# A change to a kernel

A Trainium2 kernel in raw Bass. Each change is traced through the code before it is run; then its result is given, and at the end why.

## The inputs

The reference program's inputs, by name, type and shape:

~~~text
x: float32 [32, 256, 128]
adj: float32 [32, 256, 256]
L0_gnn_w_se: float32 [3, 128]
L0_gnn_b_se: float32 [3]
L0_gnn_conv1_w: float32 [128, 128, 1]
L0_gnn_bn1_g: float32 [128]
L0_gnn_bn1_b: float32 [128]
L0_gnn_bn1_m: float32 [128]
L0_gnn_bn1_v: float32 [128]
L0_gnn_conv2_w: float32 [128, 128, 17]
L0_gnn_bn2_g: float32 [128]
L0_gnn_bn2_b: float32 [128]
L0_gnn_bn2_m: float32 [128]
L0_gnn_bn2_v: float32 [128]
L0_gnn_w_msg: float32 [128, 128]
L0_gnn_b_msg: float32 [128]
L0_gnn_w_ih: float32 [384, 256]
L0_gnn_b_ih: float32 [384]
L0_gnn_w_hh: float32 [384, 128]
L0_gnn_b_hh: float32 [384]
L0_ffn_gate_w: float32 [128, 16]
L0_ffn_gate_b: float32 [16]
L0_ffn_w1: float32 [16, 128, 256]
L0_ffn_w2: float32 [16, 128, 256]
L0_ffn_w3: float32 [16, 256, 128]
L1_gnn_W_t: float32 [128, 128]
L1_gnn_b_t: float32 [128]
L1_gnn_W_h: float32 [128, 128]
L1_gnn_theta: float32 [128, 128]
L1_ffn_gate_w: float32 [128, 8]
L1_ffn_gate_b: float32 [8]
L1_ffn_w1: float32 [8, 128, 512]
L1_ffn_b1: float32 [8, 512]
L1_ffn_w2: float32 [8, 512, 128]
L1_ffn_b2: float32 [8, 128]
L2_gnn_W_rel: float32 [128, 128]
L2_gnn_b_rel: float32 [128]
L2_gnn_W_root: float32 [128, 128]
L2_gnn_ln_gamma: float32 [128]
L2_gnn_ln_beta: float32 [128]
L2_ffn_W_fx: float32 [512, 128]
L2_ffn_b_fx: float32 [512]
L2_ffn_W_x: float32 [512, 128]
L2_ffn_b_x: float32 [512]
L2_ffn_W_slice: float32 [64, 64]
L2_ffn_b_slice: float32 [64]
L2_ffn_temperature: float32 [1, 8, 1, 1]
L2_ffn_hy_in_w: float32 [1168, 512]
L2_ffn_hy_conv_w: float32 [640, 3]
L2_ffn_hy_conv_b: float32 [640]
L2_ffn_hy_dt_bias: float32 [8]
L2_ffn_hy_A_log: float32 [8]
L2_ffn_hy_D: float32 [8]
L2_ffn_hy_fcD_w: float32 [8, 512]
L2_ffn_hy_norm_w: float32 [512]
L2_ffn_hy_out_w: float32 [512, 512]
L2_ffn_out_w: float32 [128, 512]
L2_ffn_out_b: float32 [128]
L3_gnn_Wq: float32 [128, 128]
L3_gnn_Wk: float32 [128, 128]
L3_gnn_Wv: float32 [128, 128]
L3_gnn_Wo: float32 [128, 128]
L3_gnn_bo: float32 [128]
L3_ffn_ln1_w: float32 [128]
L3_ffn_ln2_w: float32 [128]
L3_ffn_wq: float32 [128, 128]
L3_ffn_wk: float32 [64, 128]
L3_ffn_wv: float32 [64, 128]
L3_ffn_wo: float32 [128, 128]
L3_ffn_router_w: float32 [8, 128]
L3_ffn_w1: float32 [8, 341, 128]
L3_ffn_w2: float32 [8, 128, 341]
L3_ffn_w3: float32 [8, 341, 128]
~~~

## The kernel

This version passes the check below. Parts that the changes do not touch are left out, as marked.

~~~python
from contextlib import ExitStack
import numpy as np
import concourse.bass as bass
from concourse import mybir
F32 = mybir.dt.float32
F32R = mybir.dt.float32r
BF16 = mybir.dt.bfloat16
I32 = mybir.dt.int32
U32 = mybir.dt.uint32
ALU = mybir.AluOpType
ACT = mybir.ActivationFunctionType
AX = mybir.AxisListType
ds = bass.ds
P = 128
D = 128
# ... lines 16 to 18 left out
TT = TURN // P
# ... lines 20 to 36 left out
        self.at, self.cols = {}, 0
# ... lines 38 to 94 left out
def mean_variance(v, c, sem):
# ... lines 96 to 98 left out
    then(v, v.tensor_tensor(c.between[:], even[:, :, 1], odd[:, :, 1], ALU.subtract), sem, 1)
# ... lines 100 to 104 left out
def mean_square(v, out, mv, sem, turn, done):
    then(v, v.tensor_tensor(out[:], mv[:, :, 0], mv[:, :, 0], ALU.mult), sem, turn + 1)
    v.scalar_tensor_tensor(out[:], out[:], RMS_EPS, mv[:, :, 1], ALU.add, ALU.add).then_inc(done, 1)
def wait_past(eng, sem, value):
    if not isinstance(value, int) or value > 0:
        eng.wait_ge(sem, value)
def counted(eng, value):
    return value if isinstance(value, int) else eng.to_reg(value)
def tiles4(ap):
    return ap.rearrange("p (k d) -> p k d", k=TT)
def phase_gnn0(nc, c):
# ... lines 116 to 121 left out
    with ExitStack() as ctx:
        def sb(name, shape):
            return ctx.enter_context(nc.sbuf_tensor("g0_" + name, shape, F32))
        def sem(name):
            return c.sem("g0_" + name)
        h = sb("h", [P, TT, D])
        hT = [sb(f"hT{i}", [P, TURN]) for i in range(2)]
        def sbr(name, shape):
            return ctx.enter_context(nc.sbuf_tensor("g0_" + name, shape, F32R))
# ... lines 131 to 144 left out
        B = c.bank
# ... lines 146 to 162 left out
        with nc.Block() as block:
# ... lines 164 to 187 left out
            def _(v):
# ... lines 189 to 196 left out
                v.tensor_tensor(taps_lo[:], conv2, taps_hi[:], ALU.subtract).then_inc(taps_split, 1)
# ... lines 198 to 212 left out
                v.tensor_tensor(bnc[:, 1:4:2], bn[:, :, 1], bnc[:, 4:6], ALU.subtract).then_inc(consts, 1)
                normalise(v, c, 0, h).then_inc(h_ready, 1)
                route.vector_begin(v)
                def residual(t):
                    v.wait_ge(out_ps, t + 1)
                    then(v, v.tensor_tensor(c.xs[:], c.X[:, ds(t * TT, TT), :], tiles4(B[0][:]), ALU.add),
                         x_done, t + 1)
                    finish_rows(v, c, t).then_inc(route.rows_in, 1)
                def turn(t, par, first, last):
# ... lines 222 to 228 left out
                    v.tensor_tensor(cpad_lo[:, :, CONV_PAD:CONV_PAD + NODES], c1[:],
                                    cpad_hi[:, :, CONV_PAD:CONV_PAD + NODES], ALU.subtract).then_inc(c1_lo_ready, 1)
# ... lines 231 to 236 left out
                    then(v, v.tensor_tensor(msg[:], tiles4(B[3][:]), w["b_msg"][:, None, :].broadcast_to([P, TT, D]),
# ... lines 238 to 288 left out
            def _(a):
                def evac_hT(t, par):
                    a.wait_ge(hT_ps, t + 1)
                    a.activation(hT[par][:], B[0][:], ACT.Copy).then_inc(hT_ready, 1)
                a.wait_ge(consts, 2)
                evac_hT(0, 0)
                def turn(t, par, first, last):
# ... lines 296 to 320 left out
                    a.activation(nmp[:], B[3][:], ACT.Copy).then_inc(nmp_ready, 1)
# ... lines 322 to 336 left out
            def _(pe):
# ... lines 338 to 349 left out
                def turn(t, par, first, last):
# ... lines 351 to 408 left out
                    for gate, done in ((0, r_ps), (2, n_ps), (1, z_ps)):
                        mm(B[5 + gate][:], w_ih[:, 0, gate, :], xconv[:], start=False, stop=True).then_inc(done, 1)
# ... lines 411 to 449 left out
def moe_state(nc, c, name, m, r, ctx):
    def sb(n, shape, dt=F32):
        return ctx.enter_context(nc.sbuf_tensor(f"{name}_{n}", shape, dt))
    r.gate = [sb(f"gate{k}", [P, TILES]) for k in range(m.top)]
    r.used = sb("used", [P, m.count])
# ... lines 455 to 460 left out
class Route:
    def __init__(self, nc, c, name, r, ctx, rows_bank, logits_bank, rank_bank, in_phase=True):
# ... lines 463 to 469 left out
        def sb(n, shape, dt=F32):
            return ctx.enter_context(nc.sbuf_tensor(f"{name}_r_{n}", shape, dt))
        def sem(n):
            return c.sem(f"{name}_r_{n}")
# ... lines 474 to 501 left out
    def of_tiles(self, bank):
        return bank[:, 0:TT * self.m.count].rearrange("p (k e) -> p k e", k=TT)
    def vector_begin(self, v):
        v.wait_ge(self.c.w_ready[self.name], 16)
        v.memset(self.r.used[:], 0.0)
# ... lines 507 to 511 left out
        v.tensor_copy(self.r.used[0:1, :], self.w["base"][0:1, :])
        v.memset(self.r.pad[:, D:D + 1], NOWHERE).then_inc(self.zeroed, 1)
    def vector_stats(self, v, t, now):
        c, at = self.c, ds(t * TT, TT)
# ... lines 516 to 521 left out
        v.tensor_tensor(self.between[:], even[:, :, 1], odd[:, :, 1], ALU.subtract).then_inc(self.merged, 1)
# ... lines 523 to 540 left out
    def vector_first(self, v, t, par, now):
# ... lines 542 to 550 left out
        v.tensor_tensor(self.logits[:], self.left[:], self.tiles_(self.key), ALU.subtract).then_inc(self.shifted, 1)
# ... lines 552 to 554 left out
        first = self.h[par][:, :, D + 1]
# ... lines 556 to 584 left out
        at = ds(t * TT, TT)
# ... lines 586 to 602 left out
    def vector_places(self, v, t, par, now):
# ... lines 604 to 606 left out
        v.tensor_tensor(r.used[:], r.used[:], self.by_expert[:], ALU.add).then_inc(self.used_ready, 1)
# ... lines 608 to 633 left out
    def pool_dispatch(self, g, t, par):
        done = counted(g, t + 1)
        g.wait_ge(self.zeroed, 2)
        g.wait_ge(self.slots_ready, done)
        g.wait_ge(self.h_ready, done)
# ... lines 639 to 643 left out
        for par in range(2):
            g.wait_ge(self.scattered[par], 16 * TT * self.m.top * (TURNS // 2))
    def scalar_rows(self, a, t, par):
        a.wait_ge(self.shift_ready, t + 1)
        for k in range(TT):
            row, out = self.src[:, ds(t * TT + k, 1), :], self.h[par][:, k:k + 1, 0:D]
            if "ln2" in self.w:
                ins = a.activation(out, row, ACT.Copy, scale=self.rstd[:, k:k + 1])
# ... lines 652 to 654 left out
    def scalar_hT(self, a, t):
        a.wait_ge(self.hT_ps, t + 1)
        wait_past(a, self.logits_ps, t)
        if "ln2" in self.w:
            a.activation(self.hT[:], self.rows_bank[:], ACT.Copy, scale=self.w["ln2"]).then_inc(self.hT_ready, 1)
        else:
            a.activation(self.hT[:], self.rows_bank[:], ACT.Copy).then_inc(self.hT_ready, 1)
# ... lines 662 to 688 left out
    def tensor_rank(self, pe, t):
# ... lines 690 to 699 left out
        pe.matmul(rank, r.ones[:], self.experts_(r.used), start=False, stop=True).then_inc(self.rank_ps, 1)
def moe_table(nc, c, name, m, w, r):
    E, B = m.count, c.bank
    with ExitStack() as ctx:
        def sb(n, shape, dt=F32):
            return ctx.enter_context(nc.sbuf_tensor(f"{name}_t_{n}", shape, dt))
        def sem(n):
            return c.sem(f"{name}_t_{n}")
# ... lines 708 to 711 left out
        expert, number, first, limit, past, local = (sb(n, [P, 2]) for n in "expert number first limit past local".split())
# ... lines 713 to 719 left out
        with nc.Block() as block:
            @block.tensor
            def _(pe):
                pe.matmul(B[0][:, 0:E], r.ones[:], r.used[:], start=True, stop=True).then_inc(count_ps, 1)
# ... lines 724 to 734 left out
            def _(v):
                n = 0
                def done(ins):
# ... lines 738 to 742 left out
                done(v.tensor_tensor(count[:], B[0][:, 0:E], w["base"], ALU.subtract))
                done(v.tensor_scalar(count_i[:], count[:], float(P - 1), None, ALU.add))
                done(v.tensor_scalar(whole_i[:], count_i[:], 2 ** 32 - P, None, ALU.bitwise_and))
                v.tensor_copy(room[:], whole_i[:])
                done(v.tensor_copy(ends[0][:], whole_i[:]))
                at, far = 0, 1
                while far < E:
                    v.tensor_copy(ends[1 - at][:, 0:far], ends[at][:, 0:far])
                    done(v.tensor_tensor(ends[1 - at][:, far:], ends[at][:, far:], ends[at][:, 0:E - far], ALU.add))
                    at, far = 1 - at, far * 2
                done(v.tensor_tensor(passed[:], both(ends[at][:]), wide(w["tile_row"]), ALU.is_le))
                v.tensor_reduce(number[:], passed[:], AX.X, ALU.add)
                done(v.tensor_tensor(part[:], passed[:], both(room[:]), ALU.mult))
                v.tensor_scalar(expert[:], number[:], float(E - 1), None, ALU.min)
                v.tensor_scalar(past[:], number[:], float(E), float(TOKENS), ALU.is_ge, ALU.mult)
                done(v.tensor_reduce(first[:], part[:], AX.X, ALU.add))
                v.tensor_scalar(number[:], expert[:], -1.0, float(E), ALU.mult, ALU.add)
                done(v.tensor_tensor(local[:], w["tile_row"], first[:], ALU.subtract))
                v.tensor_tensor(local[:], local[:], past[:], ALU.add)
                done(v.tensor_tensor(passed[:], both(w["order"]), wide(number[:]), ALU.is_equal))
                done(v.tensor_tensor(part[:], passed[:], both(count[:]), ALU.mult))
                done(v.tensor_reduce(limit[:], part[:], AX.X, ALU.add))
                done(v.tensor_tensor(local[:], local[:], limit[:], ALU.min))
                done(v.scalar_tensor_tensor(local[:], expert[:], float(REGION), local[:], ALU.mult, ALU.add))
# ... lines 767 to 774 left out
                done(v.tensor_copy(packed[:], four[:, :, 3]))
                for k in (2, 1, 0):
                    done(v.scalar_tensor_tensor(packed[:], packed[:], float(E), four[:, :, k], ALU.mult, ALU.add))
                v.tensor_copy(r.experts[:], packed[:])
def moe_experts(nc, c, name, m, w, r):
    E, NCH, B = m.count, m.chunks, c.bank
# ... lines 781 to 786 left out
    with ExitStack() as ctx:
        def sb(n, shape, dt=F32):
            return ctx.enter_context(nc.sbuf_tensor(f"{name}_e_{n}", shape, dt))
        def sem(n):
            return c.sem(f"{name}_e_{n}")
# ... lines 792 to 814 left out
        with nc.Block() as block:
# ... lines 816 to 826 left out
            def _(g):
                def scatter(q, par, first, last):
                    done = counted(g, q + 1)
                    g.wait_ge(filled, 1)
                    g.wait_ge(y_ready, done)
# ... lines 832 to 886 left out
            def _(a):
                def evac_xT(q, par):
                    a.wait_ge(xT_ps, q + 1)
                    wait_past(a, h_ps, (q - 1) * Q)
                    if "ln2" in w:
                        a.activation(xT[par][:], B[0][:], ACT.Copy, scale=w["ln2"]).then_inc(xT_ready, 1)
                    else:
                        a.activation(xT[par][:], B[0][:], ACT.Copy).then_inc(xT_ready, 1)
                evac_xT(0, 0)
                def evac_hidT(q, par, k):
# ... lines 897 to 899 left out
                    a.activation(hidT[k % 2][:], B[5][:, 0:NCH * P], ACT.Copy if m.gated else ACT.Relu).then_inc(hidT_ready, 1)
# ... lines 901 to 959 left out
                        first_product(q, par, k, now[k])
                        if k == 0 and not last:
                            to_features(q + 1, 1 - par)
                        if not (first and k < LAG_T):
                            transpose_hidden(*unit_before(q, par, k, LAG_T))
                        if not (first and k < LAG_Y):
                            second_product(*unit_before(q, par, k, LAG_Y), now[k - LAG_Y] if k >= LAG_Y else before[k - LAG_Y])
                every_turn(pe, quad, QUADS)
                before = quad_experts(pe, QUADS - 1)
                for k in range(LAG_Y):
                    if k < LAG_T:
                        transpose_hidden(*unit_before(QUADS, 0, k, LAG_T))
                    second_product(*unit_before(QUADS, 0, k, LAG_Y), before[k - LAG_Y])
def moe_combine(nc, c, name, m, w, r):
    ends = name == c.order[-1]
    with ExitStack() as ctx:
        def sb(n, shape, dt=F32):
            return ctx.enter_context(nc.sbuf_tensor(f"{name}_c_{n}", shape, dt))
        def sem(n):
            return c.sem(f"{name}_c_{n}")
        y = [[sb(f"y{i}{k}", [P, TT, D]) for k in range(m.top)] for i in range(2)]
        loaded = [sem(f"loaded{i}") for i in range(2)]
        weighted, summed, used = sem("weighted"), sem("summed"), sem("used")
        if m.capacity:
            finite, instead, lowest = (sb(n, [P, TT, D]) for n in ("finite", "instead", "lowest"))
            nan_fix = sem("nan_fix")
        with nc.Block() as block:
            @block.sync
            def _(sp):
                def store(t):
                    rows_ = ds(t * TT, TT)
                    sp.dma_start(c.out_tiles[:, rows_, :], c.X[:, rows_, :]).then_inc(c.x_out, 16)
                def load(t, par, first, last):
                    wait_past(sp, used, t - 1)
                    for k in range(m.top):
                        sp.dma_start(y[par][k][:], c.y_turns[k * TURNS + t]).then_inc(loaded[par], 16)
                    if ends and not (isinstance(t, int) and t < 2):
                        store(t - 2)
                every_turn(sp, load)
                if ends:
                    for t in (TURNS - 2, TURNS - 1):
                        sp.wait_ge(used, t + 1)
                        store(t)
            @block.vector
            def _(v):
                def turn(t, par, first, last):
                    rows_ = ds(t * TT, TT)
                    v.wait_ge(weighted, t + 1)
                    acc = y[par][0]
                    if m.capacity:
                        v.tensor_scalar(instead[:], acc[:], FLT_MAX, 1e4, ALU.is_gt, ALU.mult)
                        v.tensor_scalar(lowest[:], acc[:], -FLT_MAX, -1e4, ALU.is_lt, ALU.mult)
                        v.tensor_scalar(finite[:], acc[:], 0.0, 0.0, ALU.mult, ALU.is_equal).then_inc(nan_fix, 1)
                        v.wait_ge(nan_fix, t * 3 + 1)
                        then(v, v.tensor_tensor(instead[:], instead[:], lowest[:], ALU.add), nan_fix, t * 3 + 2)
                        hold(v, c)
                        then(v, v.copy_predicated(instead[:], finite[:].bitcast(I32), acc[:]), nan_fix, t * 3 + 3)
                        acc = instead
                    else:
                        for k in range(TT):
                            ins = v.scalar_tensor_tensor(acc[:, k, :], y[par][1][:, k, :], r.gate[1][:, ds(t * TT + k, 1)],
                                                         acc[:, k, :], ALU.mult, ALU.add)
                        then(v, ins, summed, t + 1)
                    then(v, v.tensor_tensor(c.X[:, rows_, :], c.X[:, rows_, :], acc[:], ALU.add), used, t + 1)
                    if not ends:
                        for k in range(TT):
                            at = ds(t * TT + k, 1)
                            v.bn_stats(c.ST[:, at, :], c.X[:, at, :])
                every_turn(v, turn)
            @block.scalar
            def _(a):
                def turn(t, par, first, last):
                    a.wait_ge(loaded[par], 8 * m.top * (t - par) + 16 * m.top)
                    for k in range(TT):
                        ins = a.activation(y[par][0][:, k, :], y[par][0][:, k, :], ACT.Copy, scale=r.gate[0][:, ds(t * TT + k, 1)])
                    ins.then_inc(weighted, 1)
                every_turn(a, turn)
LAYOUT["gnn1"] = Layout(theta=(P, D), w_t=(P, D), w_h=(P, D), b_t=(P, D))
def phase_gnn1(nc, c):
    L = LAYOUT["gnn1"]
# ... lines 1040 to 1046 stand in the diff
            return ctx.enter_context(nc.sbuf_tensor(f"g1_{n}", shape, dt))
        def sem(n):
            return c.sem(f"g1_{n}")
        h = sb("h", [P, TT, D])
        hT = [sb(f"hT{i}", [P, TURN]) for i in range(2)]
        adj = [sb(f"adj{i}", [P, 4, NODES]) for i in range(2)]
        one, ones, differ, fused = sb("one", [P, 1]), sb("ones", [P, P]), sb("differ", [P, P]), sb("fused", [P, 3, D])
# ... lines 1054 to 1059 stand in the diff
        one_ready, differ_ready, fused_ps, fused_ready = sem("one_ready"), sem("differ_ready"), sem("fused_ps"), sem("fused_ready")
# ... lines 1061 to 1068 stand in the diff
            @block.sync
            def _(sp):
                def load(t, par, first, last):
                    wait_past(sp, agg_ps, t - 1)
                    sp.dma_start(adj[par][:], c.adjT[t]).then_inc(adj_ready[par], 16)
                every_turn(sp, load)
            @block.gpsimd
            def _(g):
                def degree_norm(t, par):
                    g.wait_ge(deg_ready, t + 1)
                    g.tensor_tensor(norm[par][:], deg[:], c.minus_half[:, 0:TT], ALU.pow).then_inc(norm_ready, 1)
                route.pool_begin(g)
                degree_norm(0, 0)
                def turn(t, par, first, last):
                    if not first:
                        route.pool_rstd(g, t - 1)
                    if not last:
                        degree_norm(t + 1, 1 - par)
                    if not first and not (isinstance(t, int) and t == 1):
                        route.pool_dispatch(g, t - 2, par)
                every_turn(g, turn)
                route.pool_rstd(g, TURNS - 1)
                route.pool_dispatch(g, TURNS - 2, 0)
                route.pool_dispatch(g, TURNS - 1, 1)
                route.pool_end(g)
            @block.vector
            def _(v):
                v.memset(h[:, :, D - 1:D], 1.0)
                v.memset(ones[:], 1.0)
                then(v, v.memset(one[:], 1.0), one_ready, 1)
                then(v, v.tensor_scalar(ones[:], ones[:], last_row, None, ALU.mult), one_ready, 2)
                v.tensor_tensor(differ[:], c.ident[:], ones[:], ALU.subtract).then_inc(differ_ready, 1)
                v.wait_ge(fused_ps, 1)
                weights = B[5][:, 0:3 * D].rearrange("p (k d) -> p k d", k=3)
                v.tensor_copy(fused[:, 0, :], weights[:, 0, :])
                v.tensor_copy(fused[:, 2, :], weights[:, 2, :])
                v.scalar_tensor_tensor(fused[:, 1, :], w["b_t"], last_row, weights[:, 1, :], ALU.mult, ALU.add).then_inc(fused_ready, 1)
                def degrees(t):
                    v.wait_ge(deg_ps, t + 1)
                    wait_past(v, norm_ready, t)
                    v.tensor_scalar(deg[:], B[7][:, 0:TT], 1e-6, None, ALU.add).then_inc(deg_ready, 1)
                degrees(0)
                route.vector_begin(v)
# ... lines 1112 to 1118 stand in the diff
                    if not first and not second:
                        route.vector_places(v, t - 2, par, counted(v, t - 1))
# ... lines 1121 to 1136 stand in the diff
                        route.vector_first(v, t - 1, 1 - par, before)
                        route.vector_chosen(v, t - 1, before)
                    v.wait_ge(exp_ready, now)
                    v.scalar_tensor_tensor(c.X[:, rows_, :], ex[:], 1.0, c.X[:, rows_, :], ALU.min, ALU.add).then_inc(x_sum, 1)
                    v.wait_ge(x_sum, 2 * t + 1)
                    v.scalar_tensor_tensor(c.X[:, rows_, :], pos[:], -1.0, c.X[:, rows_, :], ALU.add, ALU.add).then_inc(x_sum, 1)
                    v.wait_ge(x_sum, 2 * t + 2)
                    for k in range(TT):
                        at = ds(t * TT + k, 1)
                        ins = v.bn_stats(c.ST[:, at, :], c.X[:, at, :])
                    ins.then_inc(route.rows_in, 1)
                    if not first:
                        route.vector_gates(v, t - 1, before)
                every_turn(v, turn)
                route.vector_stats(v, TURNS - 1, TURNS)
                route.vector_places(v, TURNS - 2, 0, TURNS - 1)
                route.vector_shift(v, TURNS - 1, 1, TURNS)
                route.vector_first(v, TURNS - 1, 1, TURNS)
                route.vector_chosen(v, TURNS - 1, TURNS)
                route.vector_gates(v, TURNS - 1, TURNS)
                route.vector_places(v, TURNS - 1, 1, TURNS)
            @block.scalar
            def _(a):
                def rows_h(t):
                    wait_past(a, hT_ps, t)
                    for k in range(TT):
                        at = ds(t * TT + k, 1)
                        ins = a.activation(h[:, k:k + 1, 0:D - 1], c.X[:, at, 0:D - 1], ACT.Identity, bias=c.shift[:, at], scale=c.rstd[:, at])
                    ins.then_inc(h_ready, 1)
                def evac_hT(t, par):
                    a.wait_ge(hT_ps, t + 1)
                    a.activation(hT[par][:], B[0][:], ACT.Copy).then_inc(hT_ready, 1)
                def front(t, par):
                    a.wait_ge(gate_ps, t + 1)
                    a.activation(gate[par][:], tiles4(B[2][:]), ACT.Tanh, scale=0.5).then_inc(gate_ready, 1)
                    a.wait_ge(norm_ready, t + 1)
                    a.wait_ge(f_ps, t + 1)
# ... lines 1174 to 1179 stand in the diff
                front(0, 0)
                def turn(t, par, first, last):
                    if not last:
                        evac_hT(t + 1, 1 - par)
                    if not first:
                        route.scalar_rows(a, t - 1, 1 - par)
                    a.wait_ge(mixed_ready, t + 1)
                    wait_past(a, x_sum, 2 * t)
                    a.activation(ex[:], mixed[par][:], ACT.Exp)
                    a.activation(pos[:], mixed[par][:], ACT.Relu).then_inc(exp_ready, 1)
                    if not last:
                        front(t + 1, 1 - par)
                    if not first:
                        route.scalar_hT(a, t - 1)
                        route.scalar_exp(a, t - 1)
                    if not (isinstance(t, int) and t >= TURNS - 2):
                        rows_h(t + 2)
                every_turn(a, turn)
                route.scalar_rows(a, TURNS - 1, 1)
                route.scalar_hT(a, TURNS - 1)
                route.scalar_exp(a, TURNS - 1)
            @block.tensor
            def _(pe):
                mm = pe.matmul
                def to_features(t):
                    pe.wait_ge(h_ready, t + 1)
                    wait_past(pe, hT_ready, t)
                    for k in range(TT):
                        ins = pe.transpose(B[0][:, k * P:(k + 1) * P], h[:, k, :], c.ident[:])
                    ins.then_inc(hT_ps, 1)
                def degrees(t, par):
                    pe.wait_ge(adj_ready[par], 8 * (t - par) + 16)
                    wait_past(pe, deg_ready, t)
                    for k in range(TT):
                        g, n = k // 2, k % 2
                        for m in range(2):
                            ins = mm(B[7][:, k:k + 1], adj[par][:, 2 * g + m, n * P:(n + 1) * P], one[:],
                                     start=(m == 0), stop=(m == 1))
# ... lines 1218 to 1226 stand in the diff
                pe.wait_ge(differ_ready, 1)
                mm(B[5][:, 0:3 * D], differ[:], W[:, 0:3 * D], start=True, stop=True).then_inc(fused_ps, 1)
                degrees(0, 0)
                to_features(0)
                pe.wait_ge(fused_ready, 1)
                front(0, 0)
                def turn(t, par, first, last):
                    if not last:
                        to_features(t + 1)
                        degrees(t + 1, 1 - par)
                    pe.wait_ge(f_ready, t + 1)
                    wait_past(pe, below, t)
                    for k in range(TT):
                        g, n = k // 2, k % 2
                        for m in range(2):
                            ins = mm(B[5][:, k * P:(k + 1) * P], adj[par][:, 2 * g + m, n * P:(n + 1) * P],
                                     f[par][:, 2 * g + m, :], start=(m == 0), stop=(m == 1))
                    ins.then_inc(agg_ps, 1)
                    if not last:
                        front(t + 1, 1 - par)
                    if not first and not (isinstance(t, int) and t == 1):
                        route.tensor_rank(pe, t - 2)
                    if not first:
                        route.tensor_hT(pe, t - 1, 1 - par)
                        route.tensor_logits(pe, t - 1)
                every_turn(pe, turn)
                route.tensor_rank(pe, TURNS - 2)
                route.tensor_hT(pe, TURNS - 1, 1)
                route.tensor_logits(pe, TURNS - 1)
                route.tensor_rank(pe, TURNS - 1)
LAYOUT["gnn2"] = Layout(w_rel=(P, D), w_root=(P, D), b_rel=(P, D), gamma=(P, D), beta=(P, D))
def phase_gnn2(nc, c):
    L = LAYOUT["gnn2"]
    W = c.block["gnn2"]
    w = {n: L.view(W, n) for n in L.at}
    B = c.bank
    def wide(ap):
        return ap[:, None, :].broadcast_to([P, TT, D])
    with ExitStack() as ctx:
        def sb(n, shape, dt=F32):
            return ctx.enter_context(nc.sbuf_tensor(f"g2_{n}", shape, dt))
        def sem(n):
            return c.sem(f"g2_{n}")
        both = [sb(f"both{i}", [P, TT, D]) for i in range(2)]
        hn = [sb(f"hn{i}", [P, TT, D]) for i in range(2)]
        h = [sb(f"h{i}", [P, TT, D]) for i in range(2)]
        hT, aggT = ([sb(f"{n}{i}", [P, TURN]) for i in range(2)] for n in ("hT", "aggT"))
        adj = [sb(f"adj{i}", [P, 4, NODES]) for i in range(2)]
        var2, rstd2, scale2, shift2, more = (sb(n, [P, TILES]) for n in "var2 rstd2 scale2 shift2 more".split())
        adj_ready = [sem(f"adj_ready{i}") for i in range(2)]
        once, var2_ready, rstd2_ready, factors = sem("once"), sem("var2_ready"), sem("rstd2_ready"), sem("factors")
        hn_ready, hg_ready, h_ready, both_ready = sem("hn_ready"), sem("hg_ready"), sem("h_ready"), sem("both_ready")
        hT_ps, hT_ready, agg_ps, agg_ready = sem("hT_ps"), sem("hT_ready"), sem("agg_ps"), sem("agg_ready")
        conv_ps, biased, x_sum = sem("conv_ps"), sem("biased"), sem("x_sum")
        with nc.Block() as block:
            @block.sync
            def _(sp):
                def load(t, par, first, last):
                    wait_past(sp, agg_ps, t - 1)
                    sp.dma_start(adj[par][:], c.adjT[t]).then_inc(adj_ready[par], 16)
                every_turn(sp, load)
            @block.gpsimd
            def _(g):
                g.wait_ge(var2_ready, 1)
                g.tensor_tensor(rstd2[:], var2[:], c.minus_half[:], ALU.pow).then_inc(rstd2_ready, 1)
                def turn(t, par, first, last):
                    g.wait_ge(hn_ready, t + 1)
                    then(g, g.tensor_tensor(hn[par][:], hn[par][:], wide(w["gamma"]), ALU.mult), hg_ready, t + 1)
                    wait_past(g, agg_ps, t - 1)
                    g.tensor_tensor(h[par][:], hn[par][:], wide(w["beta"]), ALU.add).then_inc(h_ready, 1)
                every_turn(g, turn)
            @block.vector
            def _(v):
                v.tensor_tensor(var2[:], c.rstd[:], c.rstd[:], ALU.mult).then_inc(once, 1)
                v.tensor_scalar(more[:], c.rstd[:], 1.0, None, ALU.add)
                v.wait_ge(once, 1)
                v.tensor_tensor(var2[:], var2[:], c.MV[:, :, 1], ALU.mult).then_inc(once, 1)
                v.wait_ge(once, 2)
                v.tensor_scalar(var2[:], var2[:], EPS, None, ALU.add).then_inc(var2_ready, 1)
                v.wait_ge(rstd2_ready, 1)
                v.tensor_tensor(scale2[:], c.rstd[:], rstd2[:], ALU.mult)
                v.tensor_tensor(shift2[:], c.shift[:], rstd2[:], ALU.mult).then_inc(factors, 1)
                def turn(t, par, first, last):
                    v.wait_ge(conv_ps, t + 1)
                    conv, rows_ = tiles4(B[2 + par][:]), ds(t * TT, TT)
# ... lines 1312 to 1319 left out
            def _(a):
# ... lines 1321 to 1335 left out
                def turn(t, par, first, last):
                    a.wait_ge(hT_ps, t + 1)
                    a.activation(hT[par][:], B[4 * par][:], ACT.Copy).then_inc(hT_ready, 1)
                    if not (isinstance(t, int) and t >= TURNS - 2):
                        rows_hn(t + 2, par)
                    a.wait_ge(agg_ps, t + 1)
                    a.activation(aggT[par][:], B[4 * par + 1][:], ACT.Copy).then_inc(agg_ready, 1)
# ... lines 1343 to 1345 left out
            def _(pe):
                mm = pe.matmul
                def front(t, par):
# ... lines 1349 to 1359 left out
                    ins.then_inc(agg_ps, 1)
# ... lines 1361 to 1384 left out
def phase_ffn2(nc, c):
# ... lines 1386 to 1396 left out
    B = c.bank
# ... lines 1398 to 1403 left out
    with ExitStack() as ctx:
        def sb(n, shape, dt=F32):
            return ctx.enter_context(nc.sbuf_tensor(f"f2_{n}", shape, dt))
        def sem(n):
            return c.sem(f"f2_{n}")
# ... lines 1409 to 1447 left out
        with nc.Block() as block:
# ... lines 1449 to 1470 left out
            def _(v):
# ... lines 1472 to 1482 left out
                v.tensor_tensor(differ[:], c.ident[:], ones[:], ALU.subtract).then_inc(differ_ready, 1)
                for j in range(KC):
                    ins = v.tensor_scalar(w_x[:, j, 0:D - 1], w_x[:, j, 0:D - 1], w_x[:, j, D - 1:D], None, ALU.subtract)
# ... lines 1486 to 1527 left out
                def residual(t):
# ... lines 1529 to 1531 left out
                    then(v, v.tensor_tensor(c.X[:, rows_, :], tiles4(B[1][:]), c.X[:, rows_, :], ALU.add), x_sum, t + 1)
# ... lines 1533 to 1624 left out
            def _(a):
                a.activation(neg_a[:], w["a_log"], ACT.Exp).then_inc(a_exp, 1)
                def evac_hT(t):
                    a.wait_ge(hT_ps, t + 1)
                    a.activation(hT[:], B[0][:], ACT.Copy).then_inc(hT_ready, 1)
                def pooled_piece(t, g):
                    a.wait_ge(ph_ps, t * 2 + g + 1)
                    a.activation(pooled_h[:, g, :], B[4 + 2 * g][:], ACT.Copy).then_inc(ph_ready, 1)
# ... lines 1633 to 1638 left out
                def swT_piece(t, k):
                    a.wait_ge(swT_ps, t * TT + k + 1)
                    a.activation(swT[:, k], B[0][:].rearrange("p (j n) -> p j n", j=KC), ACT.Copy).then_inc(swT_ready, 1)
# ... lines 1642 to 1644 left out
                def tail_y(t):
                    a.wait_ge(yT_ps, t + 1)
                    a.activation(ygT[:].rearrange("p k n -> p (k n)"), B[1][:], ACT.Copy).then_inc(ygT_ready, 1)
                def tail_o(t):
                    a.wait_ge(ot_ps, t + 1)
                    for hh in range(2):
                        rows_ = slice(hh * HD2, (hh + 1) * HD2)
                        ins = a.activation(otT[rows_, :, :, hh * SL:(hh + 1) * SL],
                                           B[1][rows_, :].rearrange("p (k a s) -> p k a s", k=KC, a=2), ACT.Copy)
                    ins.then_inc(otT_ready, 1)
                def tail_p(t):
                    for g in range(2):
                        a.wait_ge(pm_ps, t * 2 + g + 1)
                        a.activation(pm[:, g].rearrange("p k d -> p (k d)"), B[1 - g][:], ACT.Copy).then_inc(pm_ready, 1)
                def turn(t, par, first, last):
# ... lines 1660 to 1675 left out
                    a.activation(xpad[:, :, :, TAPS2 - 1:], B[5][:].rearrange("p (k a s) -> p k a s", k=KC, a=2), ACT.Copy).then_inc(xpad_ready, 1)
                    a.wait_ge(bcd_ps, t + 1)
                    a.activation(bcpad[:, :, :, TAPS2 - 1:], B[6][0:NS2, 0:2 * P].rearrange("p (k a s) -> p k a s", k=2, a=2), ACT.Copy)
                    a.activation(dtr[:], B[6][:, 2 * P:2 * P + 2 * HEADS2], ACT.Copy).then_inc(bcd_ready, 1)
# ... lines 1680 to 1692 left out
                    a.activation(xtok[:], B[5][:], ACT.Copy).then_inc(xtok_ready, 1)
# ... lines 1694 to 1861 left out
def phase_gnn3(nc, c):
# ... lines 1863 to 1865 left out
    B = c.bank
    NH, VW, QUADS = 8, 32, 4
    MISC, T_BANK, PV, S = (B[0][:], (B[1][:], B[6][:]), B[7][:], [B[i][:] for i in range(2, 6)])
    with ExitStack() as ctx:
        def sb(n, shape, dt=F32):
            return ctx.enter_context(nc.sbuf_tensor(f"{name}_{n}", shape, dt))
        def sem(n):
            return c.sem(f"{name}_{n}")
# ... lines 1874 to 1893 left out
        with nc.Block() as block:
# ... lines 1895 to 1911 left out
            def _(v):
# ... lines 1913 to 1945 left out
                def new_rows(t):
# ... lines 1947 to 1949 left out
                    then(v, v.tensor_tensor(c.X[:, rows_, :], tiles4(MISC), c.X[:, rows_, :], ALU.add), x_sum, t + 1)
# ... lines 1951 to 1973 left out
            def _(a):
                def evac_q(t, par):
                    a.wait_ge(q_ps, t + 1)
                    for i in range(2):
                        ins = a.activation(qm[par][:, i, :], MISC, ACT.Copy, scale=w["qmask"][:, i:i + 1])
                    ins.then_inc(q_ready, 1)
                def evac_k(t, par):
                    a.wait_ge(k_ps, t + 1)
                    a.activation(kT[par][:], MISC, ACT.Copy).then_inc(k_ready, 1)
                def evac_v(t, par):
                    a.wait_ge(v_ps, t + 1)
                    a.activation(vv[par][:, :, :, 0:HD_G], MISC.rearrange("p (k i d) -> p k i d", k=TT, i=NH),
                                 ACT.Copy).then_inc(v_ready, 1)
# ... lines 1987 to 1995 left out
                def evac_o(t, par, q):
# ... lines 1997 to 2001 left out
                    a.activation(oe[parity][:, g * NODES:(g + 1) * NODES], PV[:, 0:NODES], ACT.Copy).then_inc(oe_ready, 1)
                def evac_onT(t):
                    a.wait_ge(onT_ps, t + 1)
                    a.activation(onT[:], MISC, ACT.Copy).then_inc(onT_ready, 1)
# ... lines 2006 to 2162 left out
def phase_att3(nc, c):
# ... lines 2164 to 2167 left out
    M0, M1, T_BANK, PV = c.bank[0][:], c.bank[1][:], c.bank[6][:], c.bank[7][:]
    S = [c.bank[i][:] for i in range(2, 6)]
# ... lines 2170 to 2173 left out
    with ExitStack() as ctx:
        def sb(n, shape, dt=F32):
            return ctx.enter_context(nc.sbuf_tensor(f"{name}_{n}", shape, dt))
        def sem(n):
            return c.sem(f"{name}_{n}")
# ... lines 2179 to 2201 left out
        def since(t, turns):
            return not (isinstance(t, int) and t < turns)
        with nc.Block() as block:
# ... lines 2205 to 2221 left out
            def _(v):
# ... lines 2223 to 2268 left out
                def new_rows(t):
# ... lines 2270 to 2272 left out
                    then(v, v.tensor_tensor(c.X1[:, rows_, :], tiles4(M0), c.X1[:, rows_, :], ALU.add), x_sum, t + 1)
# ... lines 2274 to 2334 left out
            def _(a):
# ... lines 2336 to 2346 left out
                def evac_hT(t):
                    a.wait_ge(hT_ps, t + 1)
                    wait_past(a, v_ps, t)
                    a.activation(hT[:], M0, ACT.Copy, scale=w["ln1"]).then_inc(hT_ready, 1)
                def evac_v(t, par):
                    a.wait_ge(v_ps, t + 1)
                    a.activation(vv[par][:], M0.rearrange("p (k i d) -> p k i d", k=TT, i=NH), ACT.Copy).then_inc(v_ready, 1)
# ... lines 2354 to 2362 left out
                def evac_T(t, par, q, j):
# ... lines 2364 to 2366 left out
                    a.activation(probT[q][:, j, :], T_BANK[:, 0:WIDTH], ACT.Copy).then_inc(pt_ready, 1)
                def evac_o(t, q):
# ... lines 2369 to 2371 left out
                    a.activation(oe[:, q * NODES:(q + 1) * NODES], PV[:, 0:NODES], ACT.Copy).then_inc(oe_ready, 1)
                def evac_onT(t):
                    a.wait_ge(onT_ps, t + 1)
                    a.activation(onT[:], M0, ACT.Copy).then_inc(onT_ready, 1)
# ... lines 2376 to 2576 left out
def program(nc, dram, order):
    with ExitStack() as ctx:
# ... lines 2579 to 2581 left out
        def sb(name, shape, dt=F32):
            return ctx.enter_context(nc.sbuf_tensor(name, shape, dt))
        c.sem = lambda name: ctx.enter_context(nc.semaphore(name))
# ... lines 2585 to 2599 left out
        c.bank = [ctx.enter_context(nc.psum_tensor(f"bank{i}", [P, 512], F32)) for i in range(8)]
# ... lines 2601 to 2632 left out
        for k, name in enumerate(order):
# ... lines 2634 to 2640 left out
            with ExitStack() as phase:
                used = []
                def sem(n):
                    used.append(phase.enter_context(nc.semaphore(n)))
                    return used[-1]
# ... lines 2646 to 2648 left out
                with nc.Block() as block:
                    @block.gpsimd
                    def _(g):
                        for one in used:
# ... lines 2653 to 2679 left out
        first = np.concatenate([a["w1"], a["w2"]], 2) if m.gated else a["w1"]
# ... lines 2681 to 2726 left out
    first = np.concatenate([a["w1"], a["w3"]], 1)
# ... lines 2728 to 2745 left out
~~~

## The check

Each version is built for the chip and then run in the instruction-level simulator with its race detector on. The run must end, and the outputs must be finite and agree with the reference within bounds. A version can fail by a data race, a semaphore race, a deadlock, NaN or inf, wrong values, a read of memory that it has not written, or a refusal by the build. The simulator fills memory that was never written with NaN and refuses most reads of bytes that still belong to an earlier tile.

## Change 1, to the kernel above

~~~diff
--- before.py
+++ after.py
@@ -1040,7 +1040,6 @@
     W = c.block["gnn1"]
     w = {n: L.view(W, n) for n in L.at}
     B = c.bank
-    HET = (B[3], B[6])
     last_row = c.ident[:, P - 1:P]
     with ExitStack() as ctx:
         def sb(n, shape, dt=F32):
@@ -1054,6 +1053,7 @@
         deg = sb("deg", [P, TT])
         norm = [sb(f"norm{i}", [P, TT]) for i in range(2)]
         f = [sb(f"f{i}", [P, TT, D]) for i in range(2)]
+        het = [sb(f"het{i}", [P, TT, D]) for i in range(2)]
         gate = [sb(f"gate{i}", [P, TT, D]) for i in range(2)]
         mixed = [sb(f"mixed{i}", [P, TT, D]) for i in range(2)]
         diff, ex, pos = sb("diff", [P, TT, D]), sb("ex", [P, TT, D]), sb("pos", [P, TT, D])
@@ -1061,8 +1061,8 @@
         adj_ready = [sem(f"adj_ready{i}") for i in range(2)]
         h_ready, hT_ps, hT_ready = sem("h_ready"), sem("hT_ps"), sem("hT_ready")
         deg_ps, deg_ready, norm_ready = sem("deg_ps"), sem("deg_ready"), sem("norm_ready")
-        f_ps, f_ready, gate_ps, gate_ready, het_ps = sem("f_ps"), sem("f_ready"), sem("gate_ps"), sem("gate_ready"), sem("het_ps")
-        agg_ps, diff_ready, scaled, mixed_ready = sem("agg_ps"), sem("diff_ready"), sem("scaled"), sem("mixed_ready")
+        f_ps, f_ready, gate_ps, gate_ready, het_ps, het_ready = sem("f_ps"), sem("f_ready"), sem("gate_ps"), sem("gate_ready"), sem("het_ps"), sem("het_ready")
+        agg_ps, scaled, mixed_ready = sem("agg_ps"), sem("scaled"), sem("mixed_ready")
         exp_ready, below, x_sum = sem("exp_ready"), sem("below"), sem("x_sum")
         route = Route(nc, c, "ffn1", c.moe, ctx, B[4], B[4], B[4])
         with nc.Block() as block:
@@ -1112,7 +1112,6 @@
                 def turn(t, par, first, last):
                     second = isinstance(t, int) and t == 1
                     rows_, now = ds(t * TT, TT), counted(v, t + 1)
-                    het = tiles4(HET[par][:])
                     if not first:
                         before = counted(v, t)
                         route.vector_stats(v, t - 1, before)
@@ -1121,16 +1120,14 @@
                     if not first:
                         route.vector_shift(v, t - 1, 1 - par, before)
                     v.wait_ge(agg_ps, now)
-                    v.wait_ge(het_ps, now)
-                    v.tensor_copy(diff[:], het).then_inc(diff_ready, 1)
-                    v.wait_ge(diff_ready, now)
+                    v.wait_ge(het_ready, now)
                     for k in range(TT):
                         ins = v.scalar_tensor_tensor(diff[:, k, :], B[5][:, k * P:(k + 1) * P], norm[par][:, k:k + 1],
-                                                     diff[:, k, :], ALU.mult, ALU.subtract)
+                                                     het[par][:, k, :], ALU.mult, ALU.subtract)
                     then(v, ins, below, now)
                     v.wait_ge(gate_ready, now)
                     then(v, v.scalar_tensor_tensor(diff[:], gate[par][:], 1.0, diff[:], ALU.add, ALU.mult), scaled, now)
-                    v.scalar_tensor_tensor(mixed[par][:], diff[:], 0.5, het, ALU.mult, ALU.add).then_inc(mixed_ready, 1)
+                    v.scalar_tensor_tensor(mixed[par][:], diff[:], 0.5, het[par][:], ALU.mult, ALU.add).then_inc(mixed_ready, 1)
                     if not last:
                         degrees(t + 1)
                     if not first:
@@ -1174,6 +1171,8 @@
                     for k in range(TT):
                         ins = a.activation(f[par][:, k, :], B[1][:, k * P:(k + 1) * P], ACT.Copy, scale=norm[par][:, k:k + 1])
                     ins.then_inc(f_ready, 1)
+                    a.wait_ge(het_ps, t + 1)
+                    a.activation(het[par][:], tiles4(B[3][:]), ACT.Copy).then_inc(het_ready, 1)
                 rows_h(0)
                 evac_hT(0, 0)
                 rows_h(1)
@@ -1218,9 +1217,8 @@
                     ins.then_inc(deg_ps, 1)
                 def front(t, par):
                     pe.wait_ge(hT_ready, t + 1)
-                    for i, bank, done, used, turns in ((0, B[1], f_ps, f_ready, t), (1, B[2], gate_ps, gate_ready, t),
-                                                       (2, HET[par], het_ps, mixed_ready, t - 1)):
-                        wait_past(pe, used, turns)
+                    for i, bank, done, used in ((0, B[1], f_ps, f_ready), (1, B[2], gate_ps, gate_ready), (2, B[3], het_ps, het_ready)):
+                        wait_past(pe, used, t)
                         for k in range(TT):
                             ins = mm(bank[:, k * P:(k + 1) * P], hT[par][:, k * P:(k + 1) * P], fused[:, i, :], start=True, stop=True)
                         ins.then_inc(done, 1)
~~~

### Trace

1. The hunks in order.
 - `HET = (B[3], B[6])` goes; bank 6 leaves `phase_gnn1`.
 - `het` becomes two SBUF buffers `[P, TT, D]`, fp32.
 - Semaphore `het_ready` is added and `diff_ready` removed.
 - In the vector turn, the local `het` over PSUM goes.
 - Still in the vector turn, the `het_ps` wait, the copy into `diff` and the `diff_ready` wait go. A `het_ready` wait comes in, and both products read `het[par]`.
 - Scalar `front` gains a wait on `het_ps` and a copy of `B[3]` into `het[par]`.
 - Tensor `front` writes `B[3]` every turn, and all three products wait for value `t` of their own release semaphore.

2. Names. Does any printed line still use a removed name? `HET` stood in the vector turn and in the tensor `front`; both uses are rewritten. `diff_ready` stood only in the copy and its wait, and both are gone. With `het = tiles4(HET[par][:])` removed, `het[par]` in the vector turn resolves to the list made by `het = [sb(...) ...]`. One semaphore leaves and one comes, so the count is unchanged.

3. Shapes and operands. A bank has 512 fp32 columns and `tiles4` splits it into `TT` blocks of `D = 128`, so `TT` is 4.
 - The new activation reads `[P, 4, 128]` and writes `[P, 4, 128]`, PSUM to SBUF, fp32. ScalarE may read PSUM.
 - The first product has `in0` in bank 5, `in1 = het[par][:, k, :]` in SBUF and a `[P, 1]` scalar in SBUF. The Trainium skill's PSUM page allows a VectorE instruction one tensor input from PSUM; there is exactly one.
 - The last product now reads `diff` and `het[par]`, both SBUF and both starting at partition 0. The VectorE hang condition needs two SBUF inputs in different quadrants, so it does not arise.

4. First trip, who writes `het[0]` before the vector engine reads it? The tensor queue runs `front(0, 0)` before its turns; `wait_past(pe, used, 0)` emits nothing for an integer 0. The three products raise `f_ps`, `gate_ps` and `het_ps` to 1. Scalar `front(0, 0)` waits `gate_ps` 1, `norm_ready` 1, `f_ps` 1, raises `f_ready` to 1, then waits `het_ps` 1 and copies, raising `het_ready` to 1. Vector turn 0 waits `agg_ps` 1 and `v.wait_ge(het_ready, now)` with `now` = 1. The increment sits on the copy itself, so the bytes are written.

5. Bank 3 is now single. Can the product of turn 1 overwrite it while turn 0 is still being copied? Tensor `front(1, 1)` reaches `wait_past(pe, het_ready, 1)`. That value arrives only when the copy out of bank 3 for turn 0 has completed. In the other direction, the copy for turn 1 waits `het_ps` 2, carried by the last of the four matmuls; matmuls complete in program order, so all four have landed. In a middle trip, t = 7, `front(8, 0)` waits `het_ready` 8, which is scalar `front(7, 1)`. The vector engine no longer touches bank 3, so no third engine can collide there. The route was given `B[4]` three times, and the aggregation uses bank 5.

6. Is `het[par]` overwritten too early? Scalar `front(2, 0)` is called in scalar turn 1, after `a.wait_ge(mixed_ready, 2)`. The reads of `het[0]` in vector turn 0 are the four products before `below` and the `mixed` product, which raises `mixed_ready` to 1. Value 2 comes from turn 1's `mixed`, which follows turn 0's on the same queue. Besides, scalar turn 0 has already waited `mixed_ready` 1 explicitly. The four earlier products end before `then(v, ins, below, now)` lets the queue go on. At t = 8, `front(9, 1)` follows `mixed_ready` 9, and the last reader of `het[1]`, turn 7, gave 8.

7. The removed copy also initialised `diff`. Does anything now read `diff` before a write? The four products write all four blocks of `diff` without reading it. The in-place gate product follows `then(..., below, now)`, and `mixed` follows `then(..., scaled, now)`. Does the new first write of `diff` race with the previous turn's `mixed` reading it? Between them stands `v.wait_ge(exp_ready, now)` of the previous turn. `exp_ready` t+1 comes after the scalar queue's wait for `mixed_ready` t+1, so that read is complete.

8. The wait on `mixed_ready` left the tensor queue. What else leaned on it? For `hT[par]`, `evac_hT(t + 1, 1 - par)` waits `hT_ps` t+2, set by transposes that follow `front(t)` in the in-order tensor queue. The third product that read the same half in `front(t - 1)` is therefore done; its `het_ps` is also waited by the scalar queue now. Bank 5 has its own `wait_past(pe, below, t)`. `gate[par]` and `f[par]` are rewritten in scalar `front`, after the scalar queue's own `mixed_ready` wait.

9. The vector queue no longer waits `het_ps`. `norm[par]` was never covered by that: it reaches the vector engine through `norm_ready`, the scalar wait, `f_ready` and `agg_ps`. `agg_ps` is still waited.

10. Can the new waits form a cycle? In turn t the tensor queue needs `f_ready` t+1 and `below` t, then in `front(t + 1)` it needs `f_ready`, `gate_ready` and `het_ready`, all t+1. These come from scalar `front(t)`, run in scalar turn t-1 after `mixed_ready` t. Scalar `front(t)` needs `het_ps` t+1, the third product of tensor `front(t)`, issued in tensor turn t-1 before anything that needs scalar `front(t)`; its gate is `het_ready` t, from scalar `front(t - 1)`. The vector `mixed` of turn t needs `agg_ps` t+1 and `het_ready` t+1, both available without scalar turn t's later part. Every edge goes back to an earlier turn or an earlier line. On the last turn no `front` is called on either queue, so no wait is left over.

11. Values. The old line subtracted a copy of het from `B[5] * norm`; the new one subtracts the same fp32 values from `het[par]`. `Copy` takes no scale or bias here. The 0.5 product adds the same values.

12. Space and semaphores. Growth is 2 × 4 × 128 × 4 = 4096 bytes per partition. The total cannot be formed, because resident buffers are in left-out lines. `het_ready` has one incrementing engine; its clearing goes through `c.sem`, whose lines are partly left out.

13. Weighing. No fault was followed to a failure. The riskiest new access is the scalar copy into `het[par]` two turns later, closed by `a.wait_ge(mixed_ready, t + 1)`; the single bank 3 is closed by `wait_past(pe, used, t)` on `het_ready`. What remains is the 4 KiB of unseen SBUF budget. The forecast is that the version passes.

Verdict before the run: it passes the check (chance of passing: 92 in 100).

### Result

The version passed the check.

## Why change 1 passed

A near version was refused by the build:

~~~text
AssertionError: scalar_tensor_tensor: in0 and in1 cannot both be in PSUM; an instruction reads at most one non-scalar input from PSUM (copy one to SBUF first)
  line 1094, in phase_gnn1: @block.vector
  line 1148, in _: every_turn(v, turn)
  line 25, in every_turn: body(t, t % 2, t == 0, False)
  line 1126, in turn: ins = v.scalar_tensor_tensor(diff[:, k, :], B[5][:, k * P:(k + 1) * P], norm[par][:, k:k + 1],
~~~

From that version to this one (the hunks that bear on the fault; 2 others are left out):

~~~diff
--- before.py
+++ after.py
@@ -1055,4 +1054,5 @@
         norm = [sb(f"norm{i}", [P, TT]) for i in range(2)]
         f = [sb(f"f{i}", [P, TT, D]) for i in range(2)]
+        het = [sb(f"het{i}", [P, TT, D]) for i in range(2)]
         gate = [sb(f"gate{i}", [P, TT, D]) for i in range(2)]
         mixed = [sb(f"mixed{i}", [P, TT, D]) for i in range(2)]
@@ -1113,5 +1113,4 @@
                     second = isinstance(t, int) and t == 1
                     rows_, now = ds(t * TT, TT), counted(v, t + 1)
-                    het = tiles4(HET[par][:])
                     if not first:
                         before = counted(v, t)
@@ -1122,12 +1121,12 @@
                         route.vector_shift(v, t - 1, 1 - par, before)
                     v.wait_ge(agg_ps, now)
-                    v.wait_ge(het_ps, now)
+                    v.wait_ge(het_ready, now)
                     for k in range(TT):
                         ins = v.scalar_tensor_tensor(diff[:, k, :], B[5][:, k * P:(k + 1) * P], norm[par][:, k:k + 1],
-                                                     het[:, k, :], ALU.mult, ALU.subtract)
+                                                     het[par][:, k, :], ALU.mult, ALU.subtract)
                     then(v, ins, below, now)
                     v.wait_ge(gate_ready, now)
                     then(v, v.scalar_tensor_tensor(diff[:], gate[par][:], 1.0, diff[:], ALU.add, ALU.mult), scaled, now)
-                    v.scalar_tensor_tensor(mixed[par][:], diff[:], 0.5, het, ALU.mult, ALU.add).then_inc(mixed_ready, 1)
+                    v.scalar_tensor_tensor(mixed[par][:], diff[:], 0.5, het[par][:], ALU.mult, ALU.add).then_inc(mixed_ready, 1)
                     if not last:
                         degrees(t + 1)
@@ -1173,4 +1172,6 @@
                         ins = a.activation(f[par][:, k, :], B[1][:, k * P:(k + 1) * P], ACT.Copy, scale=norm[par][:, k:k + 1])
                     ins.then_inc(f_ready, 1)
+                    a.wait_ge(het_ps, t + 1)
+                    a.activation(het[par][:], tiles4(B[3][:]), ACT.Copy).then_inc(het_ready, 1)
                 rows_h(0)
                 evac_hT(0, 0)
@@ -1217,7 +1218,6 @@
                 def front(t, par):
                     pe.wait_ge(hT_ready, t + 1)
-                    for i, bank, done, used, turns in ((0, B[1], f_ps, f_ready, t), (1, B[2], gate_ps, gate_ready, t),
-                                                       (2, HET[par], het_ps, mixed_ready, t - 1)):
-                        wait_past(pe, used, turns)
+                    for i, bank, done, used in ((0, B[1], f_ps, f_ready), (1, B[2], gate_ps, gate_ready), (2, B[3], het_ps, het_ready)):
+                        wait_past(pe, used, t)
                         for k in range(TT):
                             ins = mm(bank[:, k * P:(k + 1) * P], hT[par][:, k * P:(k + 1) * P], fused[:, i, :], start=True, stop=True)
~~~

The easiest place to break was the first product of the vector turn. Its `in0` is `B[5][:, k * P:(k + 1) * P]`, which is PSUM, so its other tensor must lie in SBUF. The parent met that with `v.tensor_copy(diff[:], het)`. This change deletes the copy, and what keeps the operand legal is `a.activation(het[par][:], tiles4(B[3][:]), ACT.Copy).then_inc(het_ready, 1)`, with the product reading `het[par][:, k, :]`.

The near version shows what that prevents. It had also dropped the copy, but `het` was still `tiles4(HET[par][:])`, so the product took `B[5]` and a bank of `HET` together. The build refused it: "in0 and in1 cannot both be in PSUM". The rule is in the message, and the PSUM page adds that the chip would read the second such input as zeros without an error.

Order holds as well. `v.wait_ge(het_ready, now)` follows the copy's own increment. The now single bank 3 is rewritten only after `wait_past(pe, used, t)` on `het_ready`. `het[par]` is rewritten for turn t + 2 in scalar turn t + 1, after that turn's `a.wait_ge(mixed_ready, t + 1)`.

The trace in hindsight. The forecast was right. Step 3 decided it, counting one PSUM tensor input in the product; steps 4 to 6 closed the order of `het[par]` and bank 3. Step 8 holds: `to_features(t + 1)` follows `front(t)` in the tensor queue, so the wait for `hT_ps` t+2 also covers `front(t - 1)`, the last reader of `hT[1 - par]`. Steps 12 and 13 rested on left-out lines for SBUF space and semaphore clearing; the result settles that it fits and that no race was reported.

To carry over. When a change removes a copy out of PSUM that fed a two-tensor VectorE instruction, check where each remaining tensor input lives, and that the replacement copy's semaphore gates both the reader and the next write of the bank.
